# A change to a kernel

A Trainium2 kernel in raw Bass. Each change is traced through the code before it is run; then its result is given, and at the end why.

## The inputs

The reference program's inputs, by name, type and shape:

~~~text
x: float32 [2, 512, 128]
cond_1024: float32 [2, 128]
mask_BxS_bk0: bool [2, 512]
L0_cond_wi: float32 [128, 128]
L0_cond_ni: float32 [128]
L0_cond_wf: float32 [128, 128]
L0_cond_nf: float32 [128]
L0_cond_wg: float32 [128, 128]
L0_cond_ng: float32 [128]
L0_cond_wo: float32 [128, 128]
L0_cond_no_: float32 [128]
L0_cond_gn: float32 [128]
L0_cond_wm1: float32 [1024, 128]
L0_cond_nm1: float32 [128]
L0_cond_wm2: float32 [128, 512]
L0_cond_nm2: float32 [512]
L0_cond_wa0: float32 [128, 128]
L0_cond_na0: float32 [128]
L0_cond_wa1: float32 [1152, 128]
L0_cond_na1: float32 [128]
L0_cond_wa2: float32 [128, 576]
L0_cond_na2: float32 [576]
L0_cond_wa3: float32 [768, 128]
L0_cond_ba3: float32 [768]
L0_cond_na3: float32 [128]
L0_cond_wr: float32 [768]
L0_cond_wa4: float32 [768, 768]
L0_cond_ba4: float32 [768]
L0_cond_na4: float32 [768]
L1_cond_w_qkv: float32 [128, 384]
L1_cond_w_proj: float32 [128, 128]
L1_cond_b_proj: float32 [128]
L1_cond_w_fc1: float32 [128, 512]
L1_cond_b_fc1: float32 [512]
L1_cond_w_fc2: float32 [512, 128]
L1_cond_b_fc2: float32 [128]
L1_cond_w_ada: float32 [128, 768]
L1_cond_b_ada: float32 [768]
L2_cond_ada_w: float32 [128, 384]
L2_cond_ada_b: float32 [384]
L2_cond_ssm_w1: float32 [128, 128]
L2_cond_ssm_b1: float32 [128]
L2_cond_ssm_w2: float32 [128, 128]
L2_cond_ssm_b2: float32 [128]
L2_cond_bwd_w1: float32 [128, 128]
L2_cond_bwd_b1: float32 [128]
L2_cond_bwd_w2: float32 [128, 128]
L2_cond_bwd_b2: float32 [128]
L2_cond_ffada_w: float32 [128, 384]
L2_cond_ffada_b: float32 [384]
L2_cond_ff_w1: float32 [128, 256]
L2_cond_ff_b1: float32 [256]
L2_cond_ff_w2: float32 [256, 128]
L2_cond_ff_b2: float32 [128]
L3_cond_Wqkv: float32 [128, 384]
L3_cond_Wproj: float32 [128, 128]
L3_cond_bproj: float32 [128]
L3_cond_W1: float32 [128, 512]
L3_cond_b1: float32 [512]
L3_cond_W2: float32 [512, 128]
L3_cond_b2: float32 [128]
L3_cond_g1: float32 [128]
L3_cond_be1: float32 [128]
L3_cond_g2: float32 [128]
L3_cond_be2: float32 [128]
L3_cond_Wada: float32 [128, 768]
L3_cond_bada: float32 [768]
~~~

## The kernel

This version passes the check below. Parts that the changes do not touch are left out, as marked.

~~~python
import concourse.bass as bass
from concourse import mybir
from contextlib import ExitStack
F32, BF16, U8 = mybir.dt.float32, mybir.dt.bfloat16, mybir.dt.uint8
ACT = mybir.ActivationFunctionType
ALU = mybir.AluOpType
AX = mybir.AxisListType
B, S, D = 2, 512, 128
TB = S // 128
NH, HD = 16, D // 16
HG = 4
ADA = 576
ADC = 5
OUT6 = 6 * D
MAGIC = 12582912.0
SCALE = float(HD) ** -0.5
NEG = -1.0e30
PIECES = (0, 0, 0, 1, 1, 2)
PIECES_K = (0, 1, 2, 0, 1, 0)
KROWS = HD * len(PIECES)
MROW = 96
WA_N = (D, 2 * ADA, ADC * D, OUT6, 6 * OUT6)
WA_AT = (0, D, D + 2 * ADA, D + 2 * ADA + ADC * D, D + 2 * ADA + ADC * D + OUT6)
# ... lines 24 to 28 left out
ROWA = {"na0": 0, "na1": 128, "na2": 256, "na3": 832, "ba3": 960, "wr": 1728, "ba4": 2496, "na4": 3264}
ROWA_N = 4032
ATT_W = {"ada": 0, "qkv": 768, "proj": 1152, "fc1": 1280, "fc2": 1792}
ATT_WN = 2304
L2_W = {"ada": 0, "w1": 768, "w2": 1024, "f1": 1280, "f2": 1536}
L2_WN = 1792
COL = {"ada1": 0, "ada2": 4, "ada3": 8, "b1_1": 12, "b1_2a": 16, "b1_2f": 18, "b1_3": 20, "g1": 24, "be1": 25, "g2": 26, "be2": 27, "c": 28}
COL_N = 30
ROWG_N = 13 * D
def build(nc, x_in, out, wa_in, w0_in, w1_in, w2_in, w3_in, row0_in, rowa_in, rowg_in, col_in, mask_in, c_in, ident_in,
          cmask_in, inv_in, sel_in, fill_in):
    with ExitStack() as ctx:
        def sb(name, shape, dt=F32):
            return ctx.enter_context(nc.sbuf_tensor(name, shape, dt))
        sems = {}
        def sem(name):
            if name not in sems:
                sems[name] = ctx.enter_context(nc.semaphore(name))
            return sems[name]
# ... lines 48 to 51 left out
        QZ = big[:, 0:NH * B * S].rearrange("p (b h t) -> p h b t", h=NH, b=B)
        KZ = big[:, NH * B * S:].rearrange("p (b h t) -> p h b t", h=NH, b=B)
# ... lines 54 to 80 left out
        PS = [ctx.enter_context(nc.psum_tensor(f"ps{i}", [128, 512], F32)) for i in range(2)]
        E = [ctx.enter_context(nc.psum_tensor(f"pe{i}", [128, 2, 512], F32)) for i in range(2)]
        PS += [E[0][:, 0, :], E[0][:, 1, :], E[1][:, 0, :], E[1][:, 1, :]]
        PS += [ctx.enter_context(nc.psum_tensor(f"ps{i}", [128, 512], F32)) for i in range(6, 8)]
        bank = [p[:, :] for p in PS]
        st6 = sb("st6", [128, 8, 6])
        mv = sb("mv", [128, 8, 2])
        rstd = sb("rstd", [128, 8])
        var = sb("var", [128, 8])
        absum = sb("absum", [128, 12])
        mean = sb("mean", [128, 11])
        wsc = sb("wsc", [128, 11])
        m127 = sb("m127", [128, 11])
        cs = hT[0:2].rearrange("p b t -> p (b t)")[:, 0:OUT6]
        cst = sb("cst", [2, 8])
        cqT = sb("cqT", [128, 12], BF16)
        pbc = sb("pbc", [128, B, OUT6])
        mx = scr[:, 0:1024].rearrange("p (t d) -> p t d", d=D)
        vq = [scr[:, 1024 * (1 + m):1024 * (2 + m)].rearrange("p (t d) -> p t d", d=D) for m in range(3)]
        sg = [scr[:, 1024 * (4 + m):1024 * (5 + m)].rearrange("p (t d) -> p t d", d=D) for m in range(3)]
        junk = sb("junk", [128, 512])
        qT = sb("qT", [128, 3, B, S], BF16)
        q4 = sb("q4", [128, 6, 3, 4 * B])
        ssq = sb("ssq", [128, 4, 8])
        rr = sb("rr", [128, 4, 8])
        hu = scr[:, 1024:1024 + 4096].rearrange("p (t d) -> p t d", d=512)
        hv = scr[:, 5120:5120 + 4096].rearrange("p (t d) -> p t d", d=512)
        hqT = sb("hqT", [128, 2, 512], BF16)
        cT = sb("cT", [128, 2])
        cbc = sb("cbc", [128, B, 128])
        modc = sb("modc", [128, 3, 4, B])
        gbc = sb("gbc", [128, 3, B, 2, D])
        wg1 = sb("wg1", [128, 1792])
        WG1_AT = (0, 128, 640, 896, 1152, 1280)
        WG0 = ((w1, ATT_W["proj"]), (w1, ATT_W["fc2"]), (w2, L2_W["w2"]), (w2, L2_W["f2"]), (w3, ATT_W["proj"]),
               (w3, ATT_W["fc2"]))
        def gated_w(n, b, c):
            w, at = WG0[n] if b == 0 else (wg1, WG1_AT[n])
            return w[:, at + c * D:at + (c + 1) * D]
        def gate_bias(n, b):
            return gbc[:, n // 2, b, n % 2]
        spl = tern[:, 0:6 * B * S].rearrange("p (k i b t) -> p k i b t", k=2, i=3, b=B)
        resid = tern[:, 6 * B * S:6 * B * S + 4 * S].bitcast(F32).rearrange("p (k t) -> p k t", k=2)
        V = [scr[:, 4096 + 2048 * b:6144 + 2048 * b].rearrange("p (t h e) -> p t h e", t=TB, h=NH) for b in range(B)]
        P = scr[:, 0:2 * HG * S].rearrange("p (i h t) -> p i h t", i=2, h=HG)
        hid = scr[:, 0:4 * 2 * S].rearrange("p (b c t) -> p b c t", b=B, c=4)
        nm = sb("nm", [128, 2, 16])
        nm3 = sb("nm3", [128, 2, 3, 16], BF16)
        nmr = sb("nmr", [128, 16])
        nmp = sb("nmp", [48, 2, 128], BF16)
        oT = scr[:, 8192:9216].rearrange("p (k t) -> p k t", k=2)
        rec = sb("rec", [128, 2, TB, HG])
        o_tok = xn[:, :, :].rearrange("p t (h e) -> p t h e", h=NH)
        onesrow = cmask[0:3, 0, :]
        block = ctx.enter_context(nc.Block())
        def chained(eng, name):
            count = [0]
            def link(ins):
                count[0] += 1
                ins.then_inc(sem(name), 1)
                eng.wait_ge(sem(name), count[0])
            return link
        def tiles(b):
            return range(TB * b, TB * b + TB)
        def bt(b):
            return slice(TB * b, TB * b + TB)
        def wide(ap, n=TB):
            return ap.rearrange("p (o k) -> p o k", o=1).broadcast_to([128, n, ap.shape[1]])
        def per_token(ap, k=D):
            return ap.rearrange("p (t o) -> p t o", o=1).broadcast_to([128, ap.shape[1], k])
        def bank3(i):
            return bank[i].rearrange("p (t d) -> p t d", d=D)
        PARTS = ([(4, wa_f, WA_AT[4] + i * 1152, 1152, WA_AT[4] + i * 1152) for i in range(4)]
                 + [(5 + j, w0_f, W0_AT[j], W0_N[j], NWA + W0_AT[j]) for j in range(6)])
        LAYERS = {1: (w1, ATT_W), 2: (w2, L2_W), 3: (w3, ATT_W)}
        NORMS = [(1, 0, 1e-5), (1, 2, 1e-5), (2, 0, 1e-6), (2, 2, 1e-6), (3, 0, 1e-5), (3, 2, 1e-5)]
        MLPS = {1: dict(w=w1, at=ATT_W["fc1"], n=4, bias=COL["b1_1"], func=ACT.Gelu),
                2: dict(w=w2, at=L2_W["w1"], n=2, bias=COL["b1_2a"], func=ACT.Gelu),
                3: dict(w=w2, at=L2_W["f1"], n=2, bias=COL["b1_2f"], func=ACT.Gelu_apprx_tanh),
                5: dict(w=w3, at=ATT_W["fc1"], n=4, bias=COL["b1_3"], func=ACT.Gelu)}
        SEQ = ((0, "att", 1), (1, "mlp", 1), (2, "mlp", 2), (3, "mlp", 3), (4, "att", 3), (5, "mlp", 5))
        def max_steps(causal):
            steps = []
            for qt in range(TB):
                w = 128 * (qt + 1) if causal else S
                hb = max(1, 512 // w) if causal else 1
                hb = 2 if hb == 3 else min(hb, HG)
                for h in range(0, HG, hb):
                    steps.append((qt, list(range(h, min(h + hb, HG))), w))
            return steps
        START = {10: "turn", 12: "qkv", 14: "split"}
        OUTSIDE = ("turn", "qkv", "split", "norm")
        LAG = 2
        EARLY = {38: "o_turn", 40: "proj", 42: "norm", 44: "n_turn"}
        MODULATED = 46
        TURNS = [(n, b) for n, _, _ in SEQ for b in range(B) if b or n not in (1, 5)]
        MLP_NO = {n: i for i, n in enumerate(MLPS)}
        TURN_BANK, QK_BANKS, V_BANKS = 4, (2, 3, 6, 2), (5, 3)
        RING = (0, 1, 7)
        def schedule(n):
            maxima = [("max", u, i) for u in range(8) for i in range(n)]
            at, slots = 0, [[]]
            def advance(to):
                nonlocal at
                while at < min(to, len(maxima)):
                    if at in START:
                        slots[-1].append((START[at], 1))
                    slots[-1].append(maxima[at])
                    at += 1
                    if at > n and at % n == LAG:
                        slots[-1].append(("parts", at // n - 1))
            ahead = n + 8
            advance(ahead)
            last = 8 * (len(maxima) - ahead) // n
            for s in range(64):
                slots.append([])
                advance(ahead + ((s + 1) * n + 7) // 8)
                if s == last + 1:
                    slots[-1].append(("parts", 7))
                if s >= 8 and s % 8 == 5:
                    slots[-1].append(("out", s // 8 - 1))
                if s in EARLY:
                    slots[-1].append((EARLY[s], 0))
            slots.append([("out", 7), ("o_turn", 1), ("proj", 1), ("norm", 1)])
            return slots
        def ring_place(n_max, item):
            ring_items = [x for slot in schedule(n_max) for x in slot if x[0] not in OUTSIDE]
            return ring_items.index(item)
        @block.sync
        def _(sp):
            def load(dst, src, name):
                sp.dma_start(dst, src).then_inc(sem(name), 16)
            load(crow[:], c_in, "ld_cond")
            load(rowa, rowa_in, "ld_cond")
            load(col[:], col_in, "ld_col")
            load(inv[:], inv_in, "ld_const")
            load(sel[:], sel_in, "ld_const")
            load(ident[:], ident_in, "ld_const")
            load(cmask[:], cmask_in, "ld_const")
            load(wa_f[:, 0:WA_AT[4]], wa_in[:, 0:WA_AT[4]], "ld_wa")
            load(x_tok[:], x_in.rearrange("b (t p) d -> p (b t) d", p=128), "ld_x")
            load(wa_f[:, WA_AT[4]:NWA], wa_in[:, WA_AT[4]:NWA], "ld_wa4")
            load(w0_f, w0_in, "ld_w0")
            load(row0[:], row0_in.broadcast_to([128, ROW0_N]), "ld_row0")
            load(w1[:], w1_in, "ld_w123")
            load(rowg[:], rowg_in.broadcast_to([128, ROWG_N]), "ld_w123")
            load(w2[:], w2_in, "ld_w123")
            load(w3[:], w3_in, "ld_w123")
            load(maskb[:], mask_in, "ld_w123")
            sp.wait_ge(sem("tern"), len(PARTS))
            sp.wait_ge(sem("params_rows"), 1)
            q_and_k = NH * B * S
            for at in (0, q_and_k):
                load(big[KROWS:MROW, at:at + q_and_k], fill_in[0:1, :].broadcast_to([MROW - KROWS, NH * B * S]), "filled")
            load(big[MROW:MROW + 3, q_and_k:], fill_in[1:2, :].broadcast_to([3, NH * B * S]), "filled")
            for a, (layer, causal) in enumerate(((1, False), (3, True))):
                def stack(b, i0, i1):
                    for i in range(i0, i1):
                        qk, j = i // len(PIECES), i % len(PIECES)
                        if j == 0:
                            sp.wait_ge(sem(f"a{a}_split"), 2 * b + qk + 1)
                        dst, piece = ((QZ, PIECES[j]), (KZ, PIECES_K[j]))[qk]
                        sp.dma_start(dst[HD * j:HD * j + HD, :, b, :],
                                     spl[:, qk, piece, b, :]).then_inc(sem(f"a{a}_stack{b}"), 16)
                n_dma = 2 * len(PIECES)
                stack(0, 0, n_dma)
                for u in range(2 * TB):
                    if 1 <= u <= 3:
                        stack(1, (u - 1) * n_dma // 3, u * n_dma // 3)
                    b, g = u // 4, u % 4
                    sp.wait_ge(sem(f"a{a}_nmp"), u + 1)
                    sp.dma_start(QZ[MROW:MROW + 3, HG * g:HG * g + HG, b, :], nmp[:, u % 2]).then_inc(sem(f"a{a}_mrow"), 16)
            for b in range(B):
                sp.wait_ge(sem("x_done"), b + 1)
                sp.dma_start(out[b].rearrange("(t p) d -> p t d", p=128), x_tok[:, bt(b)]).then_inc(sem("stored"), 16)
            sp.wait_ge(sem("stored"), 16 * B)
        @block.gpsimd
        def _(pool):
            link = chained(pool, "pool_chain")
            def inv_root(dst, src, wait, count, done, n):
                pool.wait_ge(sem(wait), count)
                nc.gpsimd.tensor_tensor(dst, src, half[0:src.shape[0], 0:n], ALU.pow).then_inc(sem(done), 1)
            link(nc.gpsimd.memset(half[:], -0.5))
            nc.gpsimd.memset(ones[:], 1.0).then_inc(sem("ones"), 1)
            for k in range(6):
                if k in (2, 4):
                    b = k // 2 - 1
                    inv_root(rstd[:, bt(b)], var[:, bt(b)], "ln_a", b + 1, "ln_a_root", TB)
                inv_root(cst[:, 2:3], cst[:, 1:2], "c_ms", k + 1, "c_root", 1)
            def root(stage, b):
                inv_root(rstd[:, bt(b)], var[:, bt(b)], stage, b + 1, stage + "_root", TB)
            for b in range(B):
                root("ms_a", b)
            pool.wait_ge(sem("ld_w123"), 16 * 5)
            pool.wait_ge(sem("gates"), 3)
            for n, (w, at, k, layer, which) in enumerate((
                    (w1, ATT_W["proj"], 1, 0, 0), (w1, ATT_W["fc2"], 4, 0, 1), (w2, L2_W["w2"], 2, 1, 0),
                    (w2, L2_W["f2"], 2, 1, 1), (w3, ATT_W["proj"], 1, 2, 0), (w3, ATT_W["fc2"], 4, 2, 1))):
                if n == 2:
                    link(nc.gpsimd.tensor_tensor(rowg[:, 8 * D:9 * D], rowg[:, 8 * D:9 * D], rowg[:, 12 * D:13 * D], ALU.add))
                src = w[:, at:at + k * D].rearrange("p (c d) -> p c d", c=k)
                for b in (1, 0):
                    dst = wg1[:, WG1_AT[n]:WG1_AT[n] + k * D].rearrange("p (c d) -> p c d", c=k) if b else src
                    link(nc.gpsimd.tensor_tensor(dst, src, wide(gbc[:, layer, b, which], k), ALU.mult))
                    last = nc.gpsimd.tensor_tensor(gbc[:, layer, b, which], gbc[:, layer, b, which],
                                                   rowg[:, (6 + n) * D:(7 + n) * D], ALU.mult)
                last.then_inc(sem("wg"), 1)
            for b in range(B):
                pool.wait_ge(sem("sig_g"), b + 1)
                link(nc.gpsimd.tensor_tensor(vq[2][:, bt(b)], vq[2][:, bt(b)], sg[2][:, bt(b)], ALU.mult))
                nc.gpsimd.tensor_tensor(vq[2][:, bt(b)], vq[2][:, bt(b)], wide(row0[:, ROW0["gn"]:ROW0["gn"] + D]),
                                        ALU.mult).then_inc(sem("gg"), 1)
            for b in range(B):
                root("ms_o", b)
                root("ms_u", b)
            for stage in ("ln_b", "ms_b"):
                for b in range(B):
                    root(stage, b)
            for t in range(B * TB):
                pool.wait_ge(sem("hu"), t + 1)
                nc.gpsimd.tensor_tensor(hv[:, t], hu[:, t], row0[:, ROW0["nm2"]:ROW0["nm2"] + 512],
                                        ALU.mult).then_inc(sem("hv"), 1)
                if t == TB:
                    root("ms_h", 0)
            root("ms_h", 1)
            def add_bias(n, b):
                pool.wait_ge(sem("n_xn"), B * n + b + 1)
                if n == 2:
                    for t in tiles(b):
                        link(nc.gpsimd.tensor_scalar(junk[:, 0:D], gate_bias(n, b), maskf[:, t:t + 1], None, ALU.mult))
                        last = nc.gpsimd.tensor_tensor(x_tok[:, t], x_tok[:, t], junk[:, 0:D], ALU.add)
                        link(last)
                    pool.sem_inc(sem("n_bias"), 1)
                else:
                    nc.gpsimd.tensor_tensor(x_tok[:, bt(b)], x_tok[:, bt(b)], wide(gate_bias(n, b)),
                                            ALU.add).then_inc(sem("n_bias"), 1)
            def n_root(n, b):
                inv_root(rstd[:, bt(b)], var[:, bt(b)], "n_var", B * n + b + 1, "n_root", TB)
            for n, kind, layer in SEQ:
                for b in range(B):
                    if (n, b) in ((1, 0), (5, 0)):
                        continue
                    n_root(n, b)
                    if n != 2:
                        add_bias(n, b)
                    if n == 0 and b == 0:
                        pool.wait_ge(sem("hqT_ps"), B * TB)
                        link(nc.gpsimd.memset(scr[:, 4096:8192], 0.0))
                        for k in range(B):
                            nc.gpsimd.memset(V[k][:, :, :, 8:16], 1.0).then_inc(sem("v_ready"), 1)
                if kind == "att":
                    a = 0 if layer == 1 else 1
                    n_max = len(max_steps(layer == 3))
                    for u in range(8):
                        m = nm[:, u % 2]
                        pool.wait_ge(sem(f"a{a}_max"), n_max * (u + 1))
                        link(nc.gpsimd.tensor_copy(nm3[:, u % 2, 0], m))
                        link(nc.gpsimd.tensor_tensor(nmr[:], m, nm3[:, u % 2, 0], ALU.subtract))
                        link(nc.gpsimd.tensor_copy(nm3[:, u % 2, 1], nmr[:]))
                        nc.gpsimd.tensor_tensor(nm3[:, u % 2, 2], nmr[:], nm3[:, u % 2, 1],
                                                ALU.subtract).then_inc(sem(f"a{a}_nm3"), 1)
# ... lines 342 to 350 left out
        def _(dve):
            v = nc.vector
            link = chained(dve, "dve_chain")
            def ternary(j, w, at, n, to):
                for lo in range(0, n, 1152):
                    m = min(1152, n - lo)
                    src, dst = w[:, at + lo:at + lo + m], tern[:, to + lo:to + lo + m]
                    v.tensor_scalar(dst, src, wsc[:, j:j + 1], 0.5, ALU.mult, ALU.is_gt)
                    link(v.tensor_scalar(below[:, 0:m], src, wsc[:, j:j + 1], -0.5, ALU.mult, ALU.is_lt))
                    link(v.tensor_tensor(dst, dst, below[:, 0:m], ALU.subtract))
# ... lines 361 to 396 left out
            def norm_stats(b, eps, done):
                for t in tiles(b):
                    last = v.bn_stats(st6[:, t], x_tok[:, t])
                link(last)
                for t in tiles(b):
                    last = v.bn_aggr(mv[:, t], st6[:, t])
                link(last)
                v.tensor_scalar(var[:, bt(b)], mv[:, bt(b), 1], eps, None, ALU.add).then_inc(sem(done), 1)
            def normed(b, wait, count):
                dve.wait_ge(sem(wait), count)
                for t in tiles(b):
                    last = v.tensor_scalar(xn[:, t], x_tok[:, t], mv[:, t, 0:1], rstd[:, t:t + 1],
                                           ALU.subtract, ALU.mult)
                return last
            dve.wait_ge(sem("ld_cond"), 32)
            def row(name, n):
                return rowa[:, ROWA[name]:ROWA[name] + n]
            step = [0]
            def stats_rows(src, n, eps, fill, k):
                fill.pop(0)()
                dve.wait_ge(sem("c_ss"), k)
                v.tensor_scalar(cst[:, 1:2], cst[:, 0:1], 1.0 / n, eps, ALU.mult, ALU.add).then_inc(sem("c_ms"), 1)
                fill.pop(0)()
                dve.wait_ge(sem("c_root"), k)
# ... lines 421 to 443 left out
            def tern_wa(j, lo=0, n=None):
                return lambda: ternary(j, wa_f, WA_AT[j] + lo, n or WA_N[j], WA_AT[j] + lo)
            def nothing():
                pass
            def stats_x(b):
                def f():
                    if b == 0:
                        dve.wait_ge(sem("ld_x"), 16)
                    norm_stats(b, 1e-6, "ln_a")
                return f
            def normed_x(b):
                return lambda: link(normed(b, "ln_a_root", b + 1))
            def clip(i0, i1):
                def f():
                    for i in range(i0, i1):
                        _, w, at, n, _ = PARTS[i]
                        dve.wait_ge(sem("rounded"), i + 1)
                        v.tensor_scalar(w[:, at:at + n], w[:, at:at + n], MAGIC + 1.0, MAGIC - 1.0, ALU.min,
                                        ALU.max).then_inc(sem("clipped"), 1)
                return f
            def main_scales():
                dve.wait_ge(sem("ld_w0"), 16)
                weight_scales(2, 4, 11)
                dve.sem_inc(sem("wscales"), 1)
# ... lines 468 to 509 left out
            def mean_square(b, wait, src, n, eps, done):
                dve.wait_ge(sem(wait), b + 1)
                v.tensor_scalar(var[:, bt(b)], src, 1.0 / n, eps, ALU.mult, ALU.add).then_inc(sem(done), 1)
# ... lines 513 to 526 left out
            def amax(b, m, src):
                return v.tensor_reduce(q4[:, 0, m, bt(b)], src, AX.X, ALU.max, apply_absolute_value=True)
            def ints(b, m, wait, count, bk, done):
                dve.wait_ge(sem(wait), count)
                v.tensor_scalar(qT[:, m, b], bank[bk], MAGIC, None, ALU.subtract).then_inc(sem(done), 1)
# ... lines 532 to 540 left out
            def a_product(b, m):
                name = ("ni", "nf", "ng")[m]
                link(v.tensor_tensor(vq[m][:, bt(b)], mx[:, bt(b)], wide(row0[:, ROW0[name]:ROW0[name] + D]), ALU.mult))
                link(amax(b, m, vq[m][:, bt(b)]))
            def a_factors(b):
                dve.wait_ge(sem("ms_a_root"), b + 1)
                factors(b, slice(0, 3), slice(WI, WI + 3), rstd[:, bt(b)], "fac_a")
            def a_ints(b, m):
                ints(b, m, "qm_aT", 3 * b + m + 1, 4 * b + (0, 2, 0)[m], "qT_a")
            def a_dequantised(b):
                dve.wait_ge(sem("y_a"), b + 1)
                for m, bk in enumerate((1, 3, 2)):
                    last = v.tensor_tensor(vq[m][:, bt(b)], bank3(4 * b + bk), per_token(q4[:, 4, m, bt(b)]), ALU.mult)
                last.then_inc(sem("yd_a"), 1)
            def scan_input(b):
                dve.wait_ge(sem("sig_a"), b + 1)
                link(v.tensor_tensor(vq[0][:, bt(b)], vq[0][:, bt(b)], sg[0][:, bt(b)], ALU.mult))
                v.tensor_tensor(vq[0][:, bt(b)], vq[0][:, bt(b)], sg[1][:, bt(b)], ALU.mult).then_inc(sem("iv"), 1)
            def scan(b):
                dve.wait_ge(sem("fT"), b + 1)
                v.tensor_tensor_scan(oT[:, b], hT[:, b], bank[4 * b], 0.0, ALU.mult, ALU.add).then_inc(sem("scan"), 1)
            def gated_scan(b):
                dve.wait_ge(sem("o_tok"), b + 1)
                dve.wait_ge(sem("gg"), b + 1)
                v.tensor_tensor(vq[0][:, bt(b)], bank3(4 * b + 3), vq[2][:, bt(b)], ALU.mult).then_inc(sem("u_a"), 1)
            def o_product(b):
                dve.wait_ge(sem("u_a"), b + 1)
                link(v.tensor_tensor(vq[1][:, bt(b)], vq[0][:, bt(b)], wide(row0[:, ROW0["no"]:ROW0["no"] + D]), ALU.mult))
                amax(b, 0, vq[1][:, bt(b)])
# ... lines 570 to 577 left out
            def o_factors(b):
                s = bt(b)
                dve.wait_ge(sem("ms_u_root"), b + 1)
                link(v.tensor_tensor(rr[:, 1, s], rr[:, 1, s], rstd[:, s], ALU.mult))
                factors(b, 0, WO, rr[:, 1, s], "fac_o")
            def o_residual(b):
                link(gated_add(b, 0, "y_o", 4 * b + 1, 2 * D))
                norm_stats(b, 1e-6, "ln_b")
            def b_product(b):
                dve.wait_ge(sem("mx_b"), b + 1)
                link(v.tensor_tensor(xn[:, bt(b)], mx[:, bt(b)], wide(row0[:, ROW0["nm1"]:ROW0["nm1"] + D]), ALU.mult))
                link(amax(b, 0, xn[:, bt(b)]))
            def b_factors(b):
                dve.wait_ge(sem("ms_b_root"), b + 1)
                factors(b, 0, WM1, rstd[:, bt(b)], "fac_b")
            def hidden(t):
                dve.wait_ge(sem("h_sig"), t + 1)
                v.tensor_tensor(hu[:, t], bank[3 + 2 * (t % 2)], hv[:, t], ALU.mult).then_inc(sem("hu"), 1)
            def hidden_max(t):
                dve.wait_ge(sem("hv"), t + 1)
                ins = v.tensor_reduce(q4[:, 0, 1, t:t + 1], hv[:, t], AX.X, ALU.max, apply_absolute_value=True)
                if t % TB == TB - 1:
                    link(ins)
            def h_mean_square(b):
                s = bt(b)
                dq = q4[:, 4, 0, s]
                dve.wait_ge(sem("ss_h"), TB * (b + 1))
                link(v.tensor_tensor(ssq[:, 3, s], ssq[:, 3, s], dq, ALU.mult))
                link(v.tensor_tensor(ssq[:, 3, s], ssq[:, 3, s], dq, ALU.mult))
                v.tensor_scalar(var[:, s], ssq[:, 3, s], 1.0 / 512, 1e-8, ALU.mult, ALU.add).then_inc(sem("ms_h"), 1)
            def h_factors(b):
                s = bt(b)
                dve.wait_ge(sem("ms_h_root"), b + 1)
                link(v.tensor_tensor(rr[:, 2, s], q4[:, 4, 0, s], rstd[:, s], ALU.mult))
                factors(b, 1, WM2, rr[:, 2, s], "fac_h")
            def h_ints(t):
                dve.wait_ge(sem("hqT_ps"), t + 1)
                if t >= 2:
                    dve.wait_ge(sem("h_out"), t - 1)
                v.tensor_scalar(hqT[:, t % 2], bank[t % 2], MAGIC, None, ALU.subtract).then_inc(sem("hqT"), 1)
            def norm(n, b):
                norm_stats(b, NORMS[n][2], "n_var")
                n_normed(n, b)
            def h_residual(b):
                dve.wait_ge(sem("h_out"), TB * (b + 1))
                link(gated_add(b, 1, None, 6 + b, 5 * D))
                norm_stats(b, NORMS[0][2], "n_var")
            def n_normed(n, b):
                normed(b, "n_root", B * n + b + 1).then_inc(sem("n_xn"), 1)
            def split_qk(a, b, qk):
                k = 2 * b + qk
                dve.wait_ge(sem(f"a{a}_hi"), k + 1)
                v.tensor_tensor(resid[:, qk], bank[QK_BANKS[k]], spl[:, qk, 0, b], ALU.subtract).then_inc(sem(f"a{a}_r"), 1)
                dve.wait_ge(sem(f"a{a}_mid"), k + 1)
                v.tensor_tensor(spl[:, qk, 2, b], resid[:, qk], spl[:, qk, 1, b], ALU.subtract).then_inc(sem(f"a{a}_split"), 1)
            def values(a, b):
                dve.wait_ge(sem(f"a{a}_v"), b + 1)
                if a == 0 and b == 0:
                    dve.wait_ge(sem("v_ready"), 2)
                v.tensor_copy(V[b][:, :, :, 0:8].rearrange("p t h e -> p (t h) e"),
                              bank[V_BANKS[b]].rearrange("p (t e) -> p t e", e=8)).then_inc(sem(f"a{a}_vs"), 1)
# ... lines 639 to 655 left out
            scan_input(1)
            gated_scan(0)
            scan(1)
            mean_square(0, "ss_o", ssq[:, 1, bt(0)], D, 1e-5, "ms_o")
            o_product(0)
            gated_scan(1)
            u_mean_square(0)
            mean_square(1, "ss_o", ssq[:, 1, bt(1)], D, 1e-5, "ms_o")
            o_product(1)
            o_factors(0)
            u_mean_square(1)
            ints(0, 0, "qm_oT", 1, 0, "qT_o")
            o_factors(1)
            o_residual(0)
            ints(1, 0, "qm_oT", 2, 4, "qT_o")
            modulated(0, "ln_b_root", 3 * D, "mx_b")
            o_residual(1)
            mean_square(0, "ss_b", ssq[:, 0, bt(0)], D, 1e-8, "ms_b")
            b_product(0)
            modulated(1, "ln_b_root", 3 * D, "mx_b")
            b_factors(0)
            mean_square(1, "ss_b", ssq[:, 0, bt(1)], D, 1e-8, "ms_b")
            b_product(1)
            ints(0, 0, "qm_bT", 1, 2, "qT_b")
            b_factors(1)
            hidden(0)
            hidden(1)
            ints(1, 0, "qm_bT", 2, 6, "qT_b")
            for t in range(2, TB + 1):
                hidden_max(t - 2)
                hidden(t)
            hidden_max(TB - 1)
            h_mean_square(0)
            hidden(TB + 1)
            h_factors(0)
            hidden_max(TB)
            hidden(TB + 2)
            h_ints(0)
            hidden_max(TB + 1)
            hidden(TB + 3)
            h_ints(1)
            hidden_max(TB + 2)
            h_ints(2)
            hidden_max(TB + 3)
            h_mean_square(1)
            h_ints(3)
            h_factors(1)
            h_residual(0)
            h_ints(TB)
            h_ints(TB + 1)
            n_normed(0, 0)
            h_ints(TB + 2)
            h_ints(TB + 3)
            split_qk(0, 0, 0)
            split_qk(0, 0, 1)
            h_residual(1)
            n_normed(0, 1)
            for n, kind, layer in SEQ:
                if kind == "att":
                    a, causal = (0, False) if layer == 1 else (1, True)
                    if a == 1:
                        for qk in range(2):
                            split_qk(a, 0, qk)
                    values(a, 0)
                    steps = max_steps(causal)
                    ring = 0
                    for item, u, *step_ in (x for slot in schedule(len(steps)) for x in slot):
                        if item in OUTSIDE:
                            if item == "norm":
                                n_normed(n + 1, u)
                            elif item == "split":
                                for qk in range(2):
                                    split_qk(a, u, qk)
                                values(a, u)
                            continue
                        src = bank[RING[ring % len(RING)]]
                        ring += 1
                        if item == "n_turn":
                            continue
                        dve.wait_ge(sem(f"a{a}_ring"), ring)
                        if item == "max":
                            qt, hs, w = steps[step_[0]]
                            if u >= 2 and step_[0] == 0:
                                dve.wait_ge(sem(f"a{a}_nm3"), u - 1)
                            dst = nm[:, u % 2].rearrange("p (h t) -> p h t", t=TB)[:, hs[0]:hs[-1] + 1, qt]
                            v.tensor_reduce(dst, src[:, 0:w * len(hs)].rearrange("p (h w) -> p h w", w=w),
                                            AX.X, ALU.max, negate=True).then_inc(sem(f"a{a}_max"), 1)
                        elif item == "parts":
                            if u >= 2:
                                dve.wait_ge(sem(f"a{a}_mrow"), 16 * (u - 1))
                            v.tensor_copy(nmp[:, u % 2], src.bitcast(BF16)[0:48, 0:128]).then_inc(sem(f"a{a}_nmp"), 1)
                        elif item == "o_turn":
                            v.tensor_copy(hT[:, u], src).then_inc(sem(f"a{a}_oTs"), 1)
                        elif item == "proj":
                            dve.wait_ge(sem("n_bias"), B * n + u + 1)
                            v.tensor_tensor(x_tok[:, bt(u)], x_tok[:, bt(u)], src.rearrange("p (t d) -> p t d", d=D),
                                            ALU.add).then_inc(sem(f"a{a}_x"), 1)
                            dve.wait_ge(sem(f"a{a}_x"), u + 1)
                            norm_stats(u, NORMS[n + 1][2], "n_var")
                        else:
                            b, g = u // 4, u % 4
                            src = src.rearrange("p (t h r) -> p t h r", t=TB, h=HG)
                            link(v.reciprocal(rec[:, u % 2], src[:, :, :, 8]))
                            v.tensor_tensor(o_tok[:, bt(b), HG * g:HG * g + HG, :], src[:, :, :, 0:8],
                                            rec[:, u % 2].rearrange("p t (h o) -> p t h o", o=1).broadcast_to([128, TB, HG, 8]),
                                            ALU.mult).then_inc(sem(f"a{a}_otok"), 1)
                else:
                    for b in range(B):
                        dve.wait_ge(sem("n_y"), B * MLP_NO[n] + b + 1)
                        dve.wait_ge(sem("n_bias"), B * n + b + 1)
                        if n == 2:
                            for i, t in enumerate(tiles(b)):
                                last = v.scalar_tensor_tensor(x_tok[:, t], bank[6 + b][:, i * D:(i + 1) * D],
                                                              maskf[:, t:t + 1], x_tok[:, t], ALU.mult, ALU.add)
                            link(last)
                        else:
                            link(v.tensor_tensor(x_tok[:, bt(b)], x_tok[:, bt(b)], bank3(6 + b), ALU.add))
                        if n == 5:
                            dve.sem_inc(sem("x_done"), 1)
                        else:
                            norm(n + 1, b)
        @block.scalar
        def _(act):
            s_ = nc.scalar
            link = chained(act, "act_chain")
            act.wait_ge(sem("ld_cond"), 32)
            act.wait_ge(sem("ld_col"), 16)
            s_.activation(cs[:, 0:D], crow[:], ACT.Silu).then_inc(sem("silu_c"), 1)
            s_.activation(cT[:], col[:, COL["c"]:COL["c"] + 2], ACT.Silu).then_inc(sem("silu_c"), 1)
            def squares(count, n):
                act.wait_ge(sem("c_src"), count)
                s_.activation(junk[0:2, 0:n] if n <= 512 else jrow[:, 0:n], cs[:, 0:n], ACT.Square,
                              accum_out=cst[:, 0:1]).then_inc(sem("c_ss"), 1)
                act.wait_ge(sem("c_ss"), count)
            jrow = pbc[0:2, 0, :]
            def magnitudes(j, src, to, n):
                return s_.activation(tern[:, to:to + n], src[:, 0:n], ACT.Abs, accum_out=absum[:, j:j + 1])
            def rounded(i):
                j, w, at, n, _ = PARTS[i]
                src = w[:, at:at + n]
                s_.activation(src, src, ACT.Identity, bias=magic[:, 0:1], scale=wsc[:, j:j + 1]).then_inc(sem("rounded"), 1)
            def ternaries(i0, i1):
                for i in range(i0, i1):
                    _, w, at, n, to = PARTS[i]
                    act.wait_ge(sem("clipped"), i + 1)
                    s_.activation(tern[:, to:to + n], w[:, at:at + n], ACT.Identity,
                                  bias=magic[:, 1:2]).then_inc(sem("tern"), 1)
            act.wait_ge(sem("ld_wa"), 16)
            for j in range(4):
                last = magnitudes(j, wa_f[:, WA_AT[j]:], WA_AT[j], WA_N[j])
            last.then_inc(sem("absum"), 1)
            squares(1, D)
            squares(2, D)
            act.wait_ge(sem("ld_wa4"), 16)
            part = WA_N[4] // 2
            for i, j in enumerate((4, 11)):
                magnitudes(j, wa_f[:, WA_AT[4] + i * part:], WA_AT[4] + i * part, part)
            act.wait_ge(sem("c_gate"), 1)
            s_.activation(csg[:, 0:ADA], cs[:, 0:ADA], ACT.Silu).then_inc(sem("c_sig"), 1)
            act.wait_ge(sem("ld_w0"), 16)
            for j in range(6):
                last = magnitudes(5 + j, w0_f[:, W0_AT[j]:], NWA + W0_AT[j], W0_N[j])
            last.then_inc(sem("absum"), 1)
            squares(3, ADA)
            act.wait_ge(sem("magic"), 2)
            act.wait_ge(sem("wscales"), 1)
            for i in range(3):
                rounded(i)
            squares(4, D)
            rounded(3)
            ternaries(0, 2)
            squares(5, OUT6)
            ternaries(2, 3)
            for i in range(4, len(PARTS)):
                rounded(i)
            ternaries(3, 4)
            squares(6, OUT6)
            ternaries(4, len(PARTS))
            act.wait_ge(sem("magic"), 2)
            act.wait_ge(sem("ones"), 1)
            def table(func):
                s_.activation(warm[:], ones[:, 0:1], func)
            def row_squares(b, wait, src, k, done):
                act.wait_ge(sem(wait), b + 1)
                for i, t in enumerate(tiles(b)):
                    last = s_.activation(junk[:, i * D:(i + 1) * D], src(b, i, t), ACT.Square, accum_out=ssq[:, k, t:t + 1])
                last.then_inc(sem(done), 1)
                act.wait_ge(sem(done), b + 1)
            def quantise(b, wait, count, src, m, dst, done):
                act.wait_ge(sem(wait), count)
                for t in tiles(b):
                    last = s_.activation(dst[:, t], src[:, t], ACT.Identity, bias=magic[:, 0:1], scale=q4[:, 3, m, t:t + 1])
                last.then_inc(sem(done), 1)
# ... lines 849 to 876 left out
            def gate(t):
                act.wait_ge(sem("h_ps"), t + 1)
                s_.activation(hv[:, t], bank[2 + 2 * (t % 2)], ACT.Silu, scale=q4[:, 4, 0, t:t + 1]).then_inc(sem("h_sig"), 1)
            def hidden_squares(t):
                act.wait_ge(sem("hu"), t + 1)
                if t >= 1:
                    act.wait_ge(sem("ss_h"), t)
                s_.activation(junk[:, 0:512], hu[:, t], ACT.Square, accum_out=ssq[:, 3, t:t + 1]).then_inc(sem("ss_h"), 1)
            def quantised_hidden(t):
                act.wait_ge(sem("fac_h"), t // TB + 1)
                s_.activation(hv[:, t], hv[:, t], ACT.Identity, bias=magic[:, 0:1],
                              scale=q4[:, 3, 1, t:t + 1]).then_inc(sem("qm_h"), 1)
# ... lines 889 to 897 left out
            def modulate(n, b, src, name, count):
                l, k, _ = NORMS[n]
                act.wait_ge(sem(name), count)
                if n == 0:
                    act.wait_ge(sem("gates"), 3)
                s_.activation(hT[:, b], src, ACT.Identity, bias=modc[:, l - 1, k, b:b + 1],
                              scale=modc[:, l - 1, k + 1, b:b + 1]).then_inc(sem("n_hT"), 1)
# ... lines 905 to 915 left out
                    def unit_out(u):
                        act.wait_ge(sem(f"a{a}_pv"), TB * (u + 1))
                        if u >= 2:
                            act.wait_ge(sem(f"a{a}_otok"), u - 1)
                        s_.copy(oT[:, u % 2], bank[6]).then_inc(sem(f"a{a}_pvs"), 1)
# ... lines 921 to 952 left out
        def _(pe):
# ... lines 954 to 998 left out
            def turn(bk, src, b, done=None):
                for i, t in enumerate(tiles(b)):
                    last = t_.transpose(bank[bk][:, i * D:(i + 1) * D], src[:, t], ident[:])
                if done:
                    last.then_inc(sem(done), 1)
            def product(bk, m, b, j):
                at = NWA + W0_AT[j - 5]
                for i in range(TB):
                    last = t_.matmul(bank[bk][:, i * D:(i + 1) * D], qT[:, m, b, i * D:(i + 1) * D], tern[:, at:at + D],
                                     start=True, stop=True)
                return last
# ... lines 1010 to 1046 left out
            def turned_hidden(t):
                pe.wait_ge(sem("qm_h"), t + 1)
                if t >= 2:
                    pe.wait_ge(sem("hqT"), t - 1)
                for c in range(4):
                    last = t_.transpose(bank[t % 2][:, c * D:(c + 1) * D], hv[:, t, c * D:(c + 1) * D], ident[:])
                last.then_inc(sem("hqT_ps"), 1)
# ... lines 1054 to 1071 left out
            def attention_turn(n, b):
                pe.wait_ge(sem("n_xn"), B * n + b + 1)
                turn(TURN_BANK, xn, b, "n_T")
# ... lines 1075 to 1098 left out
            def mlp_in(n, b, c):
                m = MLPS[n]
                i = m["n"] * b + c
                if i >= 4:
                    pe.wait_ge(sem(f"n{n}_hid"), i - 3)
                t_.matmul(bank[2 + i % 4], m["w"][:, m["at"] + c * D:m["at"] + (c + 1) * D], hT[:, b],
                          start=True, stop=True).then_inc(sem(f"n{n}_h"), 1)
            for n, kind, layer in SEQ:
                if kind == "att":
                    a, causal = (0, False) if layer == 1 else (1, True)
                    if n != 0:
                        attention_turn(n, 0)
                        attention_products(n, 0)
                    steps = max_steps(causal)
                    ring = 0
                    slots = schedule(len(steps))
                    kinds = []
                    def consumed(r):
                        if kinds[r] == "n_turn":
                            pe.wait_ge(sem("n_hT"), B * (n + 1) + 1)
                            return
                        name = {"max": "max", "parts": "nmp", "out": "otok", "o_turn": "oTs", "proj": "x"}[kinds[r]]
                        pe.wait_ge(sem(f"a{a}_{name}"), kinds[:r + 1].count(kinds[r]))
                    def ring_item(item, u, i=0):
                        if item in OUTSIDE:
                            if item == "turn":
                                attention_turn(n, u)
                            elif item == "qkv":
                                attention_products(n, u)
                            return
                        b, g = u // 4, u % 4
                        r = len(kinds)
                        kinds.append(item)
                        if r >= len(RING):
                            consumed(r - len(RING))
                        dst = bank[RING[r % len(RING)]]
                        if item == "parts":
                            pe.wait_ge(sem(f"a{a}_nm3"), u + 1)
                            last = t_.transpose(dst.bitcast(BF16)[0:48, 0:128], nm3[:, u % 2].rearrange("p i k -> p (i k)"),
                                                cmask[:, 0])
                        elif item == "out":
                            pe.wait_ge(sem(f"a{a}_pvs"), u + 1)
                            for k in range(TB):
                                last = t_.transpose(dst[:, k * D:(k + 1) * D], oT[:, u % 2, k * D:(k + 1) * D], ident[:])
                        elif item in ("o_turn", "n_turn"):
                            if item == "o_turn":
                                pe.wait_ge(sem(f"a{a}_otok"), 4 * (u + 1))
                            else:
                                pe.wait_ge(sem("n_xn"), B * (n + 1) + u + 1)
                            for k, t in enumerate(tiles(u)):
                                last = t_.transpose(dst[:, k * D:(k + 1) * D], xn[:, t], ident[:])
                        elif item == "proj":
                            pe.wait_ge(sem(f"a{a}_oTs"), u + 1)
                            pe.wait_ge(sem("wg"), 6)
                            for k in range(TB):
                                last = t_.matmul(dst[:, k * D:(k + 1) * D], hT[:, u, k * D:(k + 1) * D],
                                                 gated_w(n, u, 0), start=True, stop=True)
                        else:
                            qt, hs, wd = steps[i]
                            if u == 4 and i == 0:
                                pe.wait_ge(sem(f"a{a}_split"), 4)
                                pe.wait_ge(sem(f"a{a}_stack1"), 16 * 2 * len(PIECES))
                            for k, h in enumerate(hs):
                                o = dst[:, k * wd:(k + 1) * wd]
                                last = t_.matmul(o, QZ[0:MROW, HG * g + h, b, qt * 128:(qt + 1) * 128],
                                                 KZ[0:MROW, HG * g + h, b, 0:wd], start=True, stop=not causal)
                                if causal:
                                    last = t_.matmul(o[:, wd - 128:wd], cmask[:, 0], cmask[:, 1], start=False, stop=True)
                        last.then_inc(sem(f"a{a}_ring"), 1)
                    def probs_out(u, kt):
                        b, g = u // 4, u % 4
                        q0 = 128 * kt if causal else 0
                        pe.wait_ge(sem(f"a{a}_p"), 2 * (TB * u + kt + 1))
                        if kt == 0 and u >= 1:
                            pe.wait_ge(sem(f"a{a}_pvs"), u)
                        for h in range(HG):
                            last = t_.matmul(bank[6][32 * h:32 * h + 32, q0:S], V[b][:, kt, HG * g + h, :],
                                             P[:, kt % 2, h, q0:S], start=(kt == 0), stop=(kt == TB - 1),
                                             tile_position=(0, 32 * h))
                        last.then_inc(sem(f"a{a}_pv"), 1)
                    pe.wait_ge(sem(f"a{a}_stack0"), 16 * 2 * len(PIECES))
                    pe.wait_ge(sem("filled"), 16 * 3)
                    pe.wait_ge(sem("n_var"), B * n + 2)
                    for x in slots[0]:
                        ring_item(*x)
                    pe.wait_ge(sem(f"a{a}_split"), 4)
                    pe.wait_ge(sem(f"a{a}_vs"), 2)
                    for s in range(64):
                        u, kt, p = s // 8, s // 2 % 4, s % 2
                        b, g = u // 4, u % 4
                        q0 = 128 * kt if causal else 0
                        if kt == 0 and p == 0:
                            pe.wait_ge(sem(f"a{a}_mrow"), 16 * (u + 1))
                        if s >= 2:
                            pe.wait_ge(sem(f"a{a}_p"), s - 1)
                        for j in range(2):
                            h = HG * g + 2 * p + j
                            o = E[s % 2][:, j, q0:S]
                            last = t_.matmul(o, KZ[0:MROW + 3, h, b, kt * 128:(kt + 1) * 128],
                                             QZ[0:MROW + 3, h, b, q0:S], start=True, stop=not causal)
                            if causal:
                                last = t_.matmul(o[:, 0:128], cmask[:, 0], cmask[:, 2], start=False, stop=True)
                        last.then_inc(sem(f"a{a}_sc"), 1)
                        for x in slots[s + 1]:
                            ring_item(*x)
                        if p == 1 and s > 1:
                            probs_out((s - 2) // 8, (s - 2) // 2 % 4)
                    probs_out(7, TB - 1)
                    pe.wait_ge(sem("n_hT"), B * (n + 1) + 1)
                    for c in range(4):
                        ring_item(*slots[65][c])
                        mlp_in(n + 1, 0, c)
                else:
                    m = MLPS[n]
                    for b in range(B):
                        if (n, b) in TURNS and b == 0:
                            pe.wait_ge(sem("n_xn"), B * n + 1)
                            turn(0, xn, 0, "n_T")
                        if (n, b) in TURNS:
                            pe.wait_ge(sem("n_hT"), B * n + b + 1)
                            for c in range(m["n"]):
                                mlp_in(n, b, c)
                        if b == 0:
                            pe.wait_ge(sem("n_xn"), B * n + 2)
                            turn(1, xn, 1, "n_T")
                        pe.wait_ge(sem(f"n{n}_hid"), m["n"] * (b + 1))
                        for i in range(TB):
                            for c in range(m["n"]):
                                last = t_.matmul(bank[6 + b][:, i * D:(i + 1) * D], hid[:, b, c, i * D:(i + 1) * D],
                                                 gated_w(n, b, c), start=(c == 0), stop=(c == m["n"] - 1))
                        last.then_inc(sem("n_y"), 1)
def kernel(**inputs):
    import ml_dtypes
    import numpy as np
    import concourse.bacc as bacc
    from concourse.bass_utils import run_bass_kernel_spmd as run
    g = {k: np.asarray(v) for k, v in inputs.items()}
    def z(name):
        return g["L0_cond_" + name]
    def chunks(w, n):
        return w.reshape(n, 128, -1).transpose(1, 0, 2).reshape(128, -1)
    wa2 = np.zeros((ADC * 128, D), np.float32)
    wa2[:ADA] = z("wa2").T
    wa = np.concatenate([z("wa0").T, z("wa1").T, chunks(wa2, ADC), z("wa3").T, chunks(z("wa4").T, 6)], 1)
    w0 = np.concatenate([z("wi").T, z("wf").T, z("wg").T, z("wo").T, z("wm1").T, chunks(z("wm2").T, 4)], 1)
    def by_feature(w):
        qk = w[:, :2 * D].reshape(D, 2, NH, HD).transpose(0, 1, 3, 2).reshape(D, 2 * D)
        return np.concatenate([qk, w[:, 2 * D:]], 1)
    w1 = np.concatenate([g["L1_cond_w_ada"], by_feature(g["L1_cond_w_qkv"]), g["L1_cond_w_proj"], g["L1_cond_w_fc1"],
                         chunks(g["L1_cond_w_fc2"], 4)], 1)
    w2 = np.concatenate([g["L2_cond_" + k] for k in ("ada_w", "ffada_w", "ssm_w1", "bwd_w1", "ssm_w2", "bwd_w2", "ff_w1")]
                        + [chunks(g["L2_cond_ff_w2"], 2)], 1)
    w3 = np.concatenate([g["L3_cond_Wada"], by_feature(g["L3_cond_Wqkv"]), g["L3_cond_Wproj"], g["L3_cond_W1"],
                         chunks(g["L3_cond_W2"], 4)], 1)
    row0 = np.concatenate([z(k) for k in ("ni", "nf", "ng", "no_", "gn", "nm1", "nm2")])[None]
    rowa = np.concatenate([z(k) for k in ("na0", "na1", "na2", "na3", "ba3", "wr", "ba4", "na4")])[None]
    ada = [g["L1_cond_b_ada"].reshape(6, 128),
           np.concatenate([g["L2_cond_ada_b"], g["L2_cond_ffada_b"]]).reshape(6, 128), g["L3_cond_bada"].reshape(6, 128)]
    rowg = np.concatenate([a[k] for a in ada for k in (2, 5)]
                          + [g["L1_cond_b_proj"], g["L1_cond_b_fc2"], g["L2_cond_ssm_b2"], g["L2_cond_ff_b2"],
                             g["L3_cond_bproj"], g["L3_cond_b2"], g["L2_cond_bwd_b2"]])[None]
    cols = [a[k] for a in ada for k in (0, 1, 3, 4)]
    cols += list(g["L1_cond_b_fc1"].reshape(4, 128)) + [g["L2_cond_ssm_b1"], g["L2_cond_bwd_b1"]]
    cols += list(g["L2_cond_ff_b1"].reshape(2, 128)) + list(g["L3_cond_b1"].reshape(4, 128))
    cols += [g["L3_cond_g1"], g["L3_cond_be1"], g["L3_cond_g2"], g["L3_cond_be2"]] + list(g["cond_1024"])
    numel = [D * D, 2 * ADA * D, D * ADA, OUT6 * D, OUT6 * OUT6, D * D, D * D, D * D, D * D, 1024 * D, 512 * D]
    i = np.arange(128)
    cmask = np.stack([np.eye(128), np.where(i[None] > i[:, None], NEG, 0.0), np.where(i[:, None] > i[None], NEG, 0.0)], 1)
    sel = np.zeros((2, B, 128), np.float32)
    for b in range(B):
        sel[b, b] = 1.0
    arrays = {
        "x": g["x"], "wa": wa, "w0": w0, "w1": w1, "w2": w2, "w3": w3, "row0": row0,
        "rowa": np.repeat(rowa, 2, 0), "rowg": rowg,
        "col": np.stack(cols, 1), "mask": g["mask_BxS_bk0"].reshape(B * TB, 128).T, "c": g["cond_1024"],
        "ident": np.eye(128, dtype=np.float32), "cmask": cmask.astype(ml_dtypes.bfloat16),
        "inv": np.tile(np.array([1.0 / k for k in numel], np.float32), (128, 1)), "sel": sel,
        "fill": np.stack([np.zeros(NH * B * S), np.ones(NH * B * S)]).astype(ml_dtypes.bfloat16),
    }
    arrays = {k: np.ascontiguousarray(v) for k, v in arrays.items()}
    nc = bacc.Bacc("TRN2", target_bir_lowering=False, num_devices=1)
    ap = {k: nc.dram_tensor("in_" + k, v.shape, mybir.dt.from_np(v.dtype), kind="ExternalInput").ap()
          for k, v in arrays.items()}
    out = nc.dram_tensor("out_x", (B, S, D), F32, kind="ExternalOutput").ap()
# ... lines 1283 to 1287 left out
~~~

## The check

Each version is built for the chip and then run in the instruction-level simulator with its race detector on. The run must end, and the outputs must be finite and agree with the reference within bounds. A version can fail by a data race, a semaphore race, a deadlock, NaN or inf, wrong values, a read of memory that it has not written, or a refusal by the build. The simulator fills memory that was never written with NaN and refuses most reads of bytes that still belong to an earlier tile.

## Change 1, to the kernel above

~~~diff
--- before.py
+++ after.py
@@ -170,7 +170,7 @@
             return steps
         START = {10: "turn", 12: "qkv", 14: "split"}
         OUTSIDE = ("turn", "qkv", "split", "norm")
-        LAG = 2
+        LAG = 8
         EARLY = {38: "o_turn", 40: "proj", 42: "norm", 44: "n_turn"}
         MODULATED = 46
         TURNS = [(n, b) for n, _, _ in SEQ for b in range(B) if b or n not in (1, 5)]
@@ -189,7 +189,7 @@
                     at += 1
                     if at > n and at % n == LAG:
                         slots[-1].append(("parts", at // n - 1))
-            ahead = n + 8
+            ahead = n + 14
             advance(ahead)
             last = 8 * (len(maxima) - ahead) // n
             for s in range(64):
~~~

### Trace

1. Hunk 1: `LAG = 2` becomes 8. It moves each ("parts", u) item for u = 0 to 6 within the list from `schedule(n)`, touching ring banks `RING` (0, 1, 7), `nm3`, `nmp`, and semaphores `nm3`, `nmp`, `mrow`, `ring`.
Hunk 2: `ahead = n + 8` becomes `n + 14`. More maxima go into slot 0, and `last`, which places ("parts", 7), falls.

2. Step counts. Non-causal: w=512, hb=1, so n=16 and 128 maxima. Causal: 1+2+4+4, so n=11 and 88 maxima. `ahead` goes 24 to 30 and 19 to 25. `last` goes 52 to 49 (8*98//16) and 50 to 45 (8*63//11).

3. Are parts 0 to 6 all emitted? The condition is `at > n and at % n == LAG`. For n=16, at = 24, 40, ..., 120; for n=11, at = 19, 30, ..., 85. Each gives parts 0 to 6 once, and 8 < 11 keeps the remainder reachable. Slots: n=16 needs 30+2k >= 16u+24, so k=8u-3; n=11 needs 25+(11k+7)//8 >= 11u+19, so k=8u-5. The old constants give the same k, since both moved by 6. Part 0 stays in slot 0.

4. Slot 0 for n=11 now reaches unit 2 (at 22 to 24). Does DVE stall for ever on `dve.wait_ge(sem(f"a{a}_nm3"), u - 1)`? It needs nm3 >= 1, made by the pool after 11 maxima, all earlier in the list. Part 0 at 19 needs the same value. The pool's preceding root and bias work depends on norms that DVE finishes before this loop. No cycle here.

5. Is `nm3[:, u % 2]` overwritten before PE transposes it? Parts u-2 sits at (u-1)n+8, before unit u's maxima at un. The pool waits for all unit-u maxima; DVE's ring wait for them implies the earlier transpose completed, matmul-class instructions being in order on PE. Ordered.

6. `stack1`: unit 4 starts in slot 18 (n=16) or slot 14 (n=11: 11k+7 >= 160). SP's last third of `stack(1, ...)` is at u=3, after nmp >= 3, hence after parts 2, in slots 13 and 11. Parts 2 precedes the wait, so it is reachable.

7. The tail: where does parts 7 land? `if s == last + 1` gives s=50 for n=16, and s=46 for n=11 (previously 53 and 51). All maxima are out by then: n=11 at s=45, 25+64 >= 88. PE's `nm3` wait of 8 can be met.

8. Which DMAs can be counted by `pe.wait_ge(sem(f"a{a}_mrow"), 16 * (u + 1))`? It runs at s=8u, before that s's ring items. Normally parts u+1 is in slot 8u+5 or 8u+3, after the wait at s=8u, so DMA u+1 cannot yet have been issued. A middle trip, n=11, u=3: wait 64 at s=24, parts 4 in slot 27. Unambiguous.

9. For n=16, the wait for 112 is at s=48 and parts 7 follows s=50. The first attention keeps that order.

10. For n=11, parts 7 is in slot 47, issued at s=46, before the wait for 112 at s=48. Can DMA 7 be issued while DMA 6 is in flight? DVE's copy waits `mrow` >= 16*(7-1) = 96, which covers DMAs 0 to 5 only. It increments nmp to 8, and SP then starts DMA 7 after merely having started DMA 6. SP has no wait on `mrow`. Thus both add 16 to `a1_mrow` with nothing ordering their completions.

11. Does the shared queue close it? The Trainium skill's DMA page says completion is not FIFO per issuing engine, and that with two DMAs in flight on one semaphore a wait can pass before the earlier one lands. So PE's wait for 112 may be met partly or wholly by DMA 7, and scores of unit 6 may read `QZ[96:99]` heads 8 to 11 of batch 1 before they land. In the old order, s=51, parts 7 came after the wait had consumed DMA 6.

12. Other tail places. `n_turn` is at slot 45; for n=11, slot 46 now holds one max and out 4, so its bank is reused first by parts 7 after score 46. That is less tight than before. For n=16, slot 46 keeps two maxima and one out. ScalarE's and part of the pool's loop lines are left out, so their dependence on positions is not judged; `ring_place` derives from the same schedule.

13. Forecast: no deadlock or overwrite appears in the printed lines. The fault that stands is the causal attention's `a1_mrow` wait for 112, which increments of DMA 6 or DMA 7 can meet. This is expected as a semaphore race, with the stale `QZ` rows its possible consequence.

Verdict before the run: it fails with a semaphore race (chance of passing: 10 in 100).

### Result

The version failed with a semaphore race.

~~~text
SemaphoreRace: SP (I-161) increments semaphore 120:a1_mrow from 112 to 128 and is not ordered after PE (I-4767)'s wait for it >= 112, which can be met by SP (I-159) (incremented it to 112) and also by this update: on hardware the wait may pass after either.
~~~

## Trying a fix

Step 10 found it: `a1_mrow` from 112 to 128 is DMA 7, the counted I-159 is DMA 6, and PE's wait for 112 is at s=48. Part 7 must follow that wait; moving only its slot keeps both new constants.

~~~diff
--- before.py
+++ after.py
@@ -196,5 +196,5 @@
                 slots.append([])
                 advance(ahead + ((s + 1) * n + 7) // 8)
-                if s == last + 1:
+                if s == max(last + 1, 48):
                     slots[-1].append(("parts", 7))
                 if s >= 8 and s % 8 == 5:
~~~

For n=11 part 7 moves from s=46 to s=48, where PE has already passed its wait for 112; the chain through `ring`, `nmp` and SP then orders DMA 7 after it. For n=16 it stays at s=50. Part 7 still precedes the wait for 128 at s=56. Its ring bank is still that of `n_turn`, two scores later than before. Left-out ScalarE lines and a fault hidden so far remain the risk, judged small. Chance of passing: 87 in 100.

The patched version passed the check.

The pass confirms that, with part 7 issued at s=48, the named pair is ordered; the patched version was not run on a chip. The patch cures the fault and keeps `LAG = 8` and `ahead = n + 14`. In the causal attention it gives back only two of the five scores by which the change had moved part 7 forward, from s=51 to s=46. A wait in SP for DMA 6's increment, before it issues DMA 7, would be another place to mend; it was not tried.

## Why change 1 failed

An increment that a wait did not count is safe when it is ordered after the wait, or after the increments that the wait counted; here it was ordered after neither. The Trainium skill's DMA page gives the ground: completion is not FIFO per issuing engine, and in-flight DMAs sharing a semaphore can satisfy a wait early. Before the change `last` = 50 protected the wait. A chip could read stale `QZ` rows; the effect on the output was not run.

The trace in hindsight. Step 10 decided it, by comparing the place of parts 7 with that of the wait. Step 11 closed the escape through SP's queue order and named the right heads, 8 to 11 of batch 1.

The recounts that decide hold: `last` of 49 and 45 in step 2, and 25+64 against 88 in step 7.

The result settles the doubt about the wait for 112. Step 12 left the unprinted ScalarE and pool lines unjudged, and the message does not concern them. The patched version showed no second fault under the check.

To carry over. When a schedule constant moves an item that triggers a DMA, recompute the separately placed last item for every step count. For each wait that counts one DMA on a shared semaphore but not the next, check that the next cannot be issued before that wait has passed, unless it is ordered after the counted DMA's increment.
